# Final normalisation of the late batches: ScalarE square roots, per-batch hand-offs between VectorE and ScalarE, and per-batch output stores

A Trainium2 kernel in raw Bass, reviewed for correctness before it was run.

## The reference

~~~python
import numpy as np
import jax
import jax.numpy as jnp
def _softmax(x, axis=-1):
    return jax.nn.softmax(x, axis=axis)
def _gelu(x):
    return jax.nn.gelu(x, approximate=True)
def _silu(x):
    return jax.nn.silu(x)
def _sigmoid(x):
    return jax.nn.sigmoid(x)
def _layernorm(x, axis=-1, eps=1e-05):
    m = jnp.mean(x, axis=axis, keepdims=True)
    v = jnp.var(x, axis=axis, keepdims=True)
    return (x - m) / jnp.sqrt(v + eps)
def _scatter_add(tgt, idx, src, axis=0):
    return tgt.at[idx].add(src)
def _segment_sum(src, seg, n):
    return jax.ops.segment_sum(src, seg, n)
kernel_name = 'mk_seq_postln_d1_jaxref_r8_83b021'
def setup_inputs(seed: int=0):
    np.random.seed(seed)
    _w = jnp.asarray
    def _L0_attn_setup():
        import jax, jax.numpy as jnp
        import numpy as np
        B, S, D = (4, 256, 128)
        def _xavier(key, shape):
            bound = float(np.sqrt(6.0 / (shape[0] + shape[1])))
            return jax.random.uniform(key, shape, dtype=jnp.float32, minval=-bound, maxval=bound)
        key = jax.random.key(seed)
        k0, k1, k2, k3 = jax.random.split(key, 4)
        return {'embeddings': jax.random.normal(k0, (B, S, D), dtype=jnp.float32), 'W_Q': _xavier(k1, (D, D)), 'W_K': _xavier(k2, (D, D)), 'W_V': _xavier(k3, (D, D))}
    _L0_attn_in = _L0_attn_setup()
    def _L0_ffn_setup():
        import jax, jax.numpy as jnp
        import numpy as np
        TOP_K = 2
        TEMP = 0.9
        EPS = 1e-05
        B, S, D, F, E = (2, 256, 128, 512, 8)
        def _moe_forward(x, gate_w, gate_b, w1, b1, w2, b2, ln_g, ln_b):
            logits = (x @ gate_w + gate_b) / TEMP
            topk_vals, topk_idx = jax.lax.top_k(logits, TOP_K)
            keep = jax.nn.one_hot(topk_idx, E, dtype=jnp.bool_).any(-2)
            masked = jnp.where(keep, logits, -jnp.inf)
            gate_probs = jax.nn.softmax(masked, axis=-1)
            h = jnp.einsum('bsd,edf->bsef', x, w1) + b1
            h = jax.nn.gelu(h, approximate=False)
            expert_out = jnp.einsum('bsef,efd->bsed', h, w2) + b2
            out = jnp.einsum('bse,bsed->bsd', gate_probs, expert_out)
            mu = out.mean(-1, keepdims=True)
            var = out.var(-1, keepdims=True)
            out = (out - mu) / jnp.sqrt(var + EPS) * ln_g + ln_b
            return out
        key = jax.random.key(seed)
        ks = jax.random.split(key, 4)
        scale_in = 1.0 / np.sqrt(D)
        scale_ff = 1.0 / np.sqrt(F)
        return {'x': jax.random.normal(ks[0], (B, S, D), jnp.float32), 'gate_w': jax.random.normal(ks[1], (D, E), jnp.float32) * scale_in, 'gate_b': jnp.zeros((E,), jnp.float32), 'w1': jax.random.normal(ks[2], (E, D, F), jnp.float32) * scale_in, 'b1': jnp.zeros((E, F), jnp.float32), 'w2': jax.random.normal(ks[3], (E, F, D), jnp.float32) * scale_ff, 'b2': jnp.zeros((E, D), jnp.float32), 'ln_g': jnp.ones((D,), jnp.float32), 'ln_b': jnp.zeros((D,), jnp.float32)}
    _L0_ffn_in = _L0_ffn_setup()
    _d = {'L0_attn_embeddings': _L0_attn_in['embeddings'], 'L0_attn_W_Q': _L0_attn_in['W_Q'], 'L0_attn_W_K': _L0_attn_in['W_K'], 'L0_attn_W_V': _L0_attn_in['W_V'], 'L0_ffn_gate_w': _L0_ffn_in['gate_w'], 'L0_ffn_gate_b': _L0_ffn_in['gate_b'], 'L0_ffn_w1': _L0_ffn_in['w1'], 'L0_ffn_b1': _L0_ffn_in['b1'], 'L0_ffn_w2': _L0_ffn_in['w2'], 'L0_ffn_b2': _L0_ffn_in['b2'], 'L0_ffn_ln_g': _L0_ffn_in['ln_g'], 'L0_ffn_ln_b': _L0_ffn_in['ln_b']}
    _x0 = _d['L0_attn_embeddings']
    _d['L0_attn_embeddings'] = jax.random.normal(jax.random.fold_in(jax.random.key(seed), 1), (8, 512, 128), dtype=_x0.dtype)
    del _x0
    return _d
def reference(L0_attn_embeddings, L0_attn_W_Q, L0_attn_W_K, L0_attn_W_V, L0_ffn_gate_w, L0_ffn_gate_b, L0_ffn_w1, L0_ffn_b1, L0_ffn_w2, L0_ffn_b2, L0_ffn_ln_g, L0_ffn_ln_b):
    def _L0_attn_ref(embeddings, W_Q, W_K, W_V):
        import jax, jax.numpy as jnp
        import numpy as np
        B, S, D = (4, 256, 128)
        def _xavier(key, shape):
            bound = float(np.sqrt(6.0 / (shape[0] + shape[1])))
            return jax.random.uniform(key, shape, dtype=jnp.float32, minval=-bound, maxval=bound)
        _, seq_len, d = embeddings.shape
        Q = embeddings @ W_Q
        K = embeddings @ W_K
        V = embeddings @ W_V
        scale = 1.0 / jnp.sqrt(jnp.float32(d))
        scores = jnp.einsum('bqd,bkd->bqk', Q, K) * scale
        causal = jnp.tril(jnp.ones((seq_len, seq_len), dtype=bool))
        scores = jnp.where(causal[None, :, :], scores, -jnp.inf)
        probs = jax.nn.softmax(scores, axis=-1)
        return jnp.einsum('bqk,bkd->bqd', probs, V)
    def _L0_ffn_ref(x, gate_w, gate_b, w1, b1, w2, b2, ln_g, ln_b):
        import jax, jax.numpy as jnp
        import numpy as np
        TOP_K = 2
        TEMP = 0.9
        EPS = 1e-05
        B, S, D, F, E = (2, 256, 128, 512, 8)
        def _moe_forward(x, gate_w, gate_b, w1, b1, w2, b2, ln_g, ln_b):
            logits = (x @ gate_w + gate_b) / TEMP
            topk_vals, topk_idx = jax.lax.top_k(logits, TOP_K)
            keep = jax.nn.one_hot(topk_idx, E, dtype=jnp.bool_).any(-2)
            masked = jnp.where(keep, logits, -jnp.inf)
            gate_probs = jax.nn.softmax(masked, axis=-1)
            h = jnp.einsum('bsd,edf->bsef', x, w1) + b1
            h = jax.nn.gelu(h, approximate=False)
            expert_out = jnp.einsum('bsef,efd->bsed', h, w2) + b2
            out = jnp.einsum('bse,bsed->bsd', gate_probs, expert_out)
            mu = out.mean(-1, keepdims=True)
            var = out.var(-1, keepdims=True)
            out = (out - mu) / jnp.sqrt(var + EPS) * ln_g + ln_b
            return out
        return _moe_forward(x, gate_w, gate_b, w1, b1, w2, b2, ln_g, ln_b)
    x = L0_attn_embeddings
    x = _layernorm(x + _L0_attn_ref(x, L0_attn_W_Q, L0_attn_W_K, L0_attn_W_V), axis=-1)
    x = _layernorm(x + _L0_ffn_ref(x, L0_ffn_gate_w, L0_ffn_gate_b, L0_ffn_w1, L0_ffn_b1, L0_ffn_w2, L0_ffn_b2, L0_ffn_ln_g, L0_ffn_ln_b), axis=-1)
    return x
_drawn_inputs = setup_inputs
def setup_inputs(seed=0):
    import zlib
    import numpy as np
    out = dict(_drawn_inputs(seed))
    spreads = {'L0_ffn_gate_b': (0.0, 0.1),
     'L0_ffn_b1': (0.0, 0.1),
     'L0_ffn_b2': (0.0, 0.1),
     'L0_ffn_ln_g': (1.0, 0.2),
     'L0_ffn_ln_b': (0.0, 0.1)}
    factors = {}
    for name, (base, spread) in spreads.items():
        noise = np.random.default_rng([zlib.crc32(name.encode()), seed]).standard_normal(out[name].shape)
        drawn = base * np.exp(spread * noise) if base else spread * noise
        out[name] = jnp.asarray(drawn.astype(out[name].dtype))
    for name, factor in factors.items():
        out[name] = (out[name] * factor).astype(out[name].dtype)
    return out
~~~

## The kernel before

This version passed the check below.

Parts that the change does not touch are left out, as marked.

~~~python
from contextlib import ExitStack
import concourse.bass as bass
from concourse import mybir
F32 = mybir.dt.float32
F16 = mybir.dt.float16
BF16 = mybir.dt.bfloat16
I32 = mybir.dt.int32
U32 = mybir.dt.uint32
U8 = mybir.dt.uint8
ALU = mybir.AluOpType
ACT = mybir.ActivationFunctionType
AX = mybir.AxisListType
P = 128
FIRST = 4
UNROLL = 8
LAG = 4
W1_LAG = 3
AHEAD = 3
W1_AHEAD = 2
PAUSE = 200
TEMPERATURE = 0.9
EPS = 1e-5
BSCALE = 64.0
MASKED = -1e30
RSQRT_MAGIC = float(0x5F3759DF)
def moe_block(nc, emb, W_Q, W_K, W_V, gate_w, gate_b, w1, b1, w2, b2, ln_g, ln_b, out):
    B, S, D = emb.shape
    E, _, F = w1.shape
    TB = S // P
    NT = B * TB
    N = NT * P
    FC = F // P
    TOPK = 2
    SCALE = float(D) ** -0.5
    assert D == P and TB == 4 and E == 8
    PARTS = (4, 6, 7, 8)
    NP = len(PARTS)
    REGION = N + P
    SLOTS = REGION * E + (E - 1) * P
    J = N * TOPK // P + E - 1
    FULL = FIRST * TB * TOPK - (E - 1)
    WHOLE = [b * TB * TOPK + E - 1 for b in PARTS]
    REST = J - FULL
    BODIES = -(-J // UNROLL)
    LAST = J - (BODIES - 1) * UNROLL
    BOUND = FULL // UNROLL
    BLOCKS = 2 * E - 1
    ROW = D + 2
    GATE, BACK = D, D + 1
    slots = nc.dram_tensor("slots", [SLOTS, ROW], F32, kind="Internal").ap()
    returned = nc.dram_tensor("returned", [TOPK * N + BLOCKS * P, D], F32, kind="Internal").ap()
    ctx = ExitStack()
    with ctx:
        def sb(name, shape, dt=F32):
            return ctx.enter_context(nc.sbuf_tensor(name, shape, dt))
        def sem(name):
            return ctx.enter_context(nc.semaphore(name))
        ident = sb("ident", [P, P])
        ident_b = sb("ident_b", [P, P], BF16)
        mask = sb("mask", [P, P], BF16)
        before = sb("before", [P, P], F16)
        ones_h = sb("ones_h", [P, P], F16)
        ones = sb("ones", [P, NP * E])
        unused = sb("unused", [P, 1])
        pause_out = sb("pause_out", [1, PAUSE])
        expert_id = sb("expert_id", [P, E])
        first_place = sb("first_place", [P, E])
        tile_start = sb("tile_start", [1, REST])
        x = sb("x", [P, NT, D])
        wq, wk, wv = (sb(n, [P, D]) for n in ("wq", "wk", "wv"))
        wqkT = sb("wqkT", [P, 2 * D])
        mqk = sb("mqk", [P, D])
        xT = sb("xT", [P, S])
        gT = sb("gT", [P, S])
        v = sb("v", [P, TB, D])
        OFF = [P * i * (i + 1) // 2 for i in range(TB + 1)]
# ... lines 77 to 124 left out
        LO = 32
        b1_rows = sb("b1_rows", [E * FC, P])
        b1_cols = sb("b1_cols", [P, E * FC])
        bias_f = sb("bias_f", [LO + E, D])
        bias_t = sb("bias_t", [LO + E, D], F16)
        bias = sb("bias", [P, D], F16)
        RING = 4
        w1_now = sb("w1_now", [P, UNROLL, F])
        slot_x = sb("slot_x", [P, UNROLL, ROW])
        slot_back = sb("slot_back", [P, J], U32)
        slot_gate = sb("slot_gate", [P, 2 * UNROLL])
        slot_xT = sb("slot_xT", [P, RING, P])
        h = sb("h", [P, RING, F])
        Y_RING = 16
        y = x[:, 0:Y_RING, :]
        SETS = [(0, 4 * TB), (4 * TB, 7 * TB), (7 * TB, 8 * TB)]
        pair = sb("pair", [P, TOPK, NT, D])
        sum_stats = sb("sum_stats", [P, NT, 6])
        sum_moments = sb("sum_moments", [P, NT, 2])
        sum_var, sum_tmp = sb("sum_var", [P, NT]), sb("sum_tmp", [P, NT])
        sum_rstd, sum_shift = sb("sum_rstd", [P, NT]), sb("sum_shift", [P, NT])
        bank = [ctx.enter_context(nc.psum_tensor(f"bank{i}", [P, 512], F32)) for i in range(8)]
        A0, A1, S01, S2, S3, T0, T1, O = bank
        score = [S01[:, 0:P], S01[:, P:3 * P], S2[:, 0:3 * P], S3[:, 0:4 * P]]
        ps_of_step = (O, A0, T0, T1)
        psH_first, psH = (S2, S3, S01, S2, S3, S01, S2, S3), (S01, S2, S3, A1)
        def psT(s):
            return ps_of_step[(s - AHEAD) % 4][:, 0:P]
        def psY(s):
            return ps_of_step[(s + LAG) % 4][:, P:P + D]
        prefix_psum = A1[:, P:P + (TB + 1) * E]
        const_ready = sem("const_ready")
# ... lines 157 to 180 left out
        emptied = sem("emptied")
        bias_loaded, bias_ready = sem("bias_loaded"), sem("bias_ready")
        b1_psum, b1_ready = sem("b1_psum"), sem("b1_ready")
        slot_loaded = [sem(f"slot_loaded{s}") for s in range(UNROLL)]
        slot_read = sem("slot_read")
        wait_held = sem("wait_held")
        w1_ready = sem("w1_ready")
        w1_loaded = [sem(f"w1_loaded{s}") for s in range(UNROLL)]
        first_psum, step_done = sem("first_psum"), sem("step_done")
        slotT_ready, h_ready, y_ready = sem("slotT_ready"), sem("h_ready"), sem("y_ready")
        y_returned = [sem(f"y_returned{s}") for s in range(Y_RING)]
        pair_loaded = [sem(f"pair_loaded{b}") for b in range(B)]
        moments_ready = [sem(f"moments_ready{n}") for n in range(len(SETS))]
        normed = [sem(f"normed{n}") for n in range(len(SETS))]
        res_ready = [sem(f"res_ready{n}") for n in range(len(SETS))]
        stored = sem("stored")
        NCONST, FIRST_CONST = 13 + B, 4
        UNITS = 3
        UNIT = [(0, 1), (2,), (3,)]
        block = ctx.enter_context(nc.Block())
        def xn(t):
            return rows[:, 0, t, 0:D]
        def returns_to(end):
            return [16 * len(range(s, end, Y_RING)) for s in range(Y_RING)]
        LOAD_AT = {b: WHOLE[0] + 14 + b for b in range(4)} | {b: WHOLE[1] + 10 + b for b in (4, 5)}
        LN_B_AT = WHOLE[0] - 3
        HEAD_AT, TAIL_AT, UNITS_A_TILE = 49, 59, 2
        NORM_AT = ((0, 0, 57), (0, 1, 69))
        LAST_ACT = TB // 2
        ORDER = ((0, 0), (0, 1), (1, 0), (1, 1), (2, 0), (2, 1))
        def units(n, tail):
            return (4 if tail else 3) * (SETS[n][1] - SETS[n][0]) // TB + 3
        @block.sync
        def _(sp):
            emb_t = emb.rearrange("b (t p) d -> b p t d", p=P)
            def load_x(b):
                sp.dma_start(x[:, b * TB:(b + 1) * TB, :], emb_t[b]).then_inc(x_loaded[b], 16)
            def copy_rows(b):
                tiles = slice(b * TB, (b + 1) * TB)
                sp.wait_ge(xn_ready, b + 1)
                sp.dma_start(rows[:, 1, tiles, 0:D], rows[:, 0, tiles, 0:D]).then_inc(rows_copied[b], 16)
            def fill_pads(e, at):
                sp.dma_start(slots[bass.ds(at, P), :], empty[:, e, :]).then_inc(padded_out, 16)
            def pad_rows():
                _, at = nc.values_load_multi_w_load_instructions(
                    pad_at[0:1, :], engines=[mybir.EngineType.SP], min_val=0, max_val=SLOTS - P,
                    skip_runtime_bounds_check_because="a region has room for a tile behind its last row")
                return at
            def tile_rows(first, n):
                _, at = nc.values_load_multi_w_load_instructions(
# ... lines 231 to 238 left out
            def load_w1(j, e):
                sp.wait_ge(step_done, j - UNROLL + 1)
                sp.dma_start(w1_now[:, j % UNROLL, :], w1[bass.ds(e, 1)].rearrange("a p f -> (a p) f")).then_inc(w1_loaded[j % UNROLL], 16)
            def load_slots(s, at):
                sp.dma_start(slot_x[:, s, :], slots[bass.ds(at, P), :]).then_inc(slot_loaded[s], 16)
            def load_pair(b):
                for k in range(TOPK):
                    sp.dma_start(pair[:, k, b * TB:(b + 1) * TB, :],
                                 returned[k * N + b * S:k * N + (b + 1) * S, :].rearrange("(p t) d -> p t d", p=P)).then_inc(pair_loaded[b], 16)
            def wait_whole(n):
                for r, done in enumerate(returns_to(WHOLE[n])):
                    sp.wait_ge(y_returned[r], done)
            load_x(0)
            sp.dma_start(wq[:], W_Q).then_inc(w_loaded, 16)
# ... lines 253 to 256 left out
            sp.dma_start(gw[:], gate_w).then_inc(gate_loaded, 16)
            sp.dma_start(gb[:], gate_b.rearrange("(a e) -> a e", a=1).broadcast_to([P, E])).then_inc(gate_loaded, 16)
            load_x(2)
            for r in (0, LO):
# ... lines 261 to 263 left out
            for row, src in ((lng, ln_g), (lnb, ln_b)):
                sp.dma_start(row[:], src.rearrange("(a e) -> a e", a=1).broadcast_to([P, D])).then_inc(small_loaded, 16)
            for e in range(E):
                sp.dma_start(w1_all[:, e, :], w1[e]).then_inc(ew_loaded, 16)
# ... lines 268 to 274 left out
            first_rows = tile_rows(0, UNROLL)
            sp.wait_ge(dispatched[0], 16 * TOPK * FIRST * TB)
            for s, at in enumerate(first_rows):
                if s == AHEAD + 1:
# ... lines 279 to 281 left out
            def body(i):
# ... lines 283 to 287 left out
                for s in range(tiles):
# ... lines 289 to 291 left out
                    if isinstance(i, int) and j == FULL:
                        sp.wait_ge(dispatched[1], 16 * TOPK * (B - FIRST) * TB)
                        sp.wait_ge(padded_out, 16 * E)
                        sp.wait_ge(emptied, 16)
# ... lines 296 to 298 left out
                    for b, at_j in LOAD_AT.items():
                        if isinstance(i, int) and j == at_j:
                            if b in (0, FIRST):
                                wait_whole(0 if b < FIRST else 1)
                            load_pair(b)
            for i in range(1, BOUND):
                body(i)
            sp.wait_ge(numbers_ready, 2)
            for e, at in enumerate(pad_rows()):
                fill_pads(e, at)
            for i in range(BOUND, BODIES):
                body(i)
            for k, e in enumerate(tile_experts(J - W1_LAG, W1_LAG)):
                load_w1(J - W1_LAG + k, e)
            wait_whole(2)
            load_pair(B - 2)
            wait_whole(3)
            load_pair(B - 1)
            out_p = out.rearrange("b (t p) d -> p (b t) d", p=P)
            for n, (t0, t1) in enumerate(SETS):
                sp.wait_ge(res_ready[n], (t1 - t0) // 2)
                sp.dma_start(out_p[:, t0:t1, :], pair[:, 1, t0:t1, :]).then_inc(stored, 16)
            sp.wait_ge(stored, 16 * len(SETS))
        @block.tensor
        def _(pe):
            def transpose_x(b):
                pe.wait_ge(x_loaded[b], 16)
                if b:
                    pe.wait_ge(v_ready, b)
                for t in range(TB):
                    m = nc.tensor.transpose(A0[:, t * P:(t + 1) * P], x[:, b * TB + t, :], ident[:])
                m.then_inc(xT_psum, 1)
            def project_g(b):
                pe.wait_ge(xT_ready, b + 1)
                nc.tensor.matmul(A0[:], mqk[:], xT[:], start=True, stop=True).then_inc(g_psum, 1)
            def project_v(b):
                pe.wait_ge(g_ready, b + 1)
                for t in range(TB):
                    m = nc.tensor.matmul(A0[:, t * P:(t + 1) * P], xT[:, t * P:(t + 1) * P], wv[:], start=True, stop=True)
                m.then_inc(v_psum, 1)
            def scores(b):
# ... lines 340 to 437 left out
            pe.wait_ge(wT_ready, 1)
            nc.tensor.matmul(A1[:, 2 * P:3 * P], wqkT[:, 0:P], wqkT[:, P:2 * P], start=True, stop=True).then_inc(m_psum, 1)
            pe.wait_ge(m_ready, 1)
            project_g(0)
# ... lines 442 to 478 left out
            def expert_numbers(first, n):
# ... lines 480 to 482 left out
                return [(pe.snap(k * (4 * FC * D)), pe.snap(k * (2 * P))) for k in e]
            def body(i, first=False, late=False, last=False):
                tiles = LAST if last else UNROLL
                e = expert_numbers(i * UNROLL, tiles)
# ... lines 487 to 515 left out
        def _(act):
            def copy_g(b):
                act.wait_ge(g_psum, b + 1)
                nc.scalar.activation(gT[:], A0[:], ACT.Copy).then_inc(g_ready, 1)
            def copy_v(b):
                act.wait_ge(v_psum, b + 1)
                nc.scalar.activation(v[:].rearrange("p t d -> p (t d)"), A0[:], ACT.Copy).then_inc(v_ready, 1)
            def copy_xnT(b):
                act.wait_ge(xnT_psum, b + 1)
                nc.scalar.activation(xnT[:], A1[:], ACT.Copy).then_inc(xnT_ready, 1)
            def copy_probsT(b, u):
                act.wait_ge(pT_psum, b * UNITS + (u + 1))
                a, n = OFF[UNIT[u][0]], OFF[UNIT[u][-1] + 1] - OFF[UNIT[u][0]]
                nc.scalar.activation(probsT[:, a:a + n], (T0, T1, T0)[u][:, 0:n], ACT.Copy).then_inc(pT_ready, 1)
            def normalise_x(b):
                act.wait_ge(rstd_ready, b + 1)
                for t in range(TB):
                    m = nc.scalar.activation(xn(b * TB + t), z[:, t, :], ACT.Identity, bias=shift[:, t:t + 1], scale=rstd[:, t:t + 1])
                m.then_inc(xn_ready, 1)
            def exponentials(b):
                for u in range(UNITS):
                    act.wait_ge(negmax_ready, b * UNITS + (u + 1))
                    for i in UNIT[u]:
                        col = slice(b * TB + i, b * TB + i + 1)
# ... lines 540 to 542 left out
            def copy_xT(b):
                act.wait_ge(xT_psum, b + 1)
                nc.scalar.activation(xT[:], A0[:], ACT.Copy).then_inc(xT_ready, 1)
            def gate_tanh(b):
                tiles = slice(b * TB, (b + 1) * TB)
                act.wait_ge(gap_ready, b + 1)
                nc.scalar.activation(egap[:, tiles], gap[:, tiles], ACT.Tanh, scale=0.5 / TEMPERATURE).then_inc(egap_ready, 1)
            def step(b):
                if b < B - 1:
# ... lines 552 to 567 left out
                if b < B - 1:
                    copy_v(b + 1)
            act.wait_ge(ones_ready, 1)
            nc.scalar.activation(egap[:, 0:1], ones[:, 0:1], ACT.Exp)
            act.wait_ge(wT_psum, 1)
            nc.scalar.activation(wqkT[:], A1[:, 0:2 * P], ACT.Copy).then_inc(wT_ready, 1)
            act.wait_ge(m_psum, 1)
            nc.scalar.activation(mqk[:], A1[:, 2 * P:3 * P], ACT.Copy, scale=SCALE).then_inc(m_ready, 1)
            copy_xT(0)
            copy_g(0)
# ... lines 578 to 581 left out
            def expert_numbers(first, n):
                _, e = nc.values_load_multi_w_load_instructions(expert_of[0:1, bass.ds(first, n)],
                                                                engines=[mybir.EngineType.Activation], min_val=0, max_val=E - 1,
                                                                skip_runtime_bounds_check_because="table_link() computes 0 .. E - 1")
                return e
            def take_w1(s, e):
                nc.scalar.activation(w1_now[:, s % UNROLL, :], w1_all[:, bass.ds(e, 1), :].rearrange("p a f -> p (a f)"),
                                     ACT.Copy).then_inc(w1_ready, 1)
            def gelu(j, s, first):
                act.wait_ge(step_done, j + 1)
                bank_ = psH_first[s] if isinstance(j, int) and j < UNROLL else psH[s % 4]
                for c in range(FC):
                    cols = slice(c * P, (c + 1) * P)
                    m = nc.scalar.activation(h[:, s % RING, cols], bank_[:, cols], ACT.Gelu,
                                             bias=b1_cols[:, c:][:, bass.ds(first, 1)])
                m.then_inc(h_ready, 1)
            def normalise(n, second, first, end):
                t0 = SETS[n][0]
                act.wait_ge(moments_ready[n], second + 1)
                for t in range(t0 + first, t0 + end, 2):
                    for k in (t, t + 1):
                        m = nc.scalar.activation(pair[:, 1, k, :], pair[:, 0, k, :], ACT.Identity,
                                                 bias=sum_shift[:, k:k + 1], scale=sum_rstd[:, k:k + 1])
                    m.then_inc(res_ready[n] if second else normed[n], 1)
            def body(i, first=False, last=False):
                tiles = LAST if last else UNROLL
                late = isinstance(i, int) and i >= BOUND
                n = tiles + W1_AHEAD if not isinstance(i, int) or i < BOUND - 1 else tiles
                e = expert_numbers(i * UNROLL + LAG, n)
                for s in range(tiles):
                    if not late and s + W1_AHEAD < n:
                        take_w1(s + W1_AHEAD, e[s + W1_AHEAD])
                    gelu(i * UNROLL + s, s, act.snap(e[s] * FC))
                    if first and s == 0:
                        normalise_x(B - 1)
                    if first and s == 2:
                        copy_xnT(B - 1)
                    if first and s == 4:
                        gate_tanh(B - 1)
                    if isinstance(i, int):
                        for k, second, at in NORM_AT:
                            t = 2 * (i * UNROLL + s - at)
                            if 0 <= t < SETS[k][1] - SETS[k][0]:
                                normalise(k, second, t, t + 2)
            act.wait_ge(ew_loaded, 16 * 2 * E)
            act.wait_ge(b1_ready, 1)
            act.wait_ge(numbers_ready, 1)
            for s, e in enumerate(expert_numbers(LAG, W1_AHEAD)):
                take_w1(s, e)
            nc.scalar.activation(unused[:], ones[:, 0:1], ACT.Gelu)
            gate_tanh(B - 2)
            body(0, first=True)
            with act.Fori(1, BOUND - 1) as i:
                body(i)
            for i in range(BOUND - 1, BODIES):
                if i == BOUND:
                    act.wait_ge(numbers_ready, 2)
                body(i, last=(i == BODIES - 1))
            normalise(0, 1, 2 * (J - 69), 12)
            normalise(1, 0, 0, 12)
            normalise(0, 1, 12, 16)
            normalise(2, 0, 0, TB)
            normalise(1, 1, 0, 12)
            normalise(2, 1, 0, LAST_ACT)
        @block.vector
        def _(dve):
            vec = nc.vector
            def maxima(b, u):
                dve.wait_ge(scores_psum, b * UNITS + (u + 1))
                for i in UNIT[u]:
                    m = vec.reduce_max(negmax[:, b * TB + i:b * TB + i + 1], score[i], AX.X, negate=True)
                m.then_inc(negmax_ready, 1)
            def residual(b):
                dve.wait_ge(attn_psum, b + 1)
                vec.reciprocal(rinv[:], rowsum[:, b * TB:(b + 1) * TB])
                dve.drain()
                if b:
                    dve.wait_ge(xn_ready, b)
                for t in range(TB):
                    m = vec.scalar_tensor_tensor(out=z[:, t, :], in0=O[:, t * P:(t + 1) * P], scalar=rinv[:, t:t + 1],
                                                 in1=x[:, b * TB + t, :], op0=ALU.mult, op1=ALU.add)
                m.then_inc(attn_read, 1)
            def rsqrt_step(i, r, variance, tmp):
# ... lines 665 to 681 left out
            def copy_slots(j, s):
# ... lines 683 to 688 left out
                vec.tensor_copy(slot_xT[:, s % RING, :], psT(s)).then_inc(slotT_ready, 1)
            def norm_and_choose(b, norm=True, choose=True, route=None, table=False):
                c = b - 1
                ctiles, buf = slice(c * TB, (c + 1) * TB), c % 2
# ... lines 693 to 698 left out
                if choose:
                    dve.wait_ge(logits_psum, b)
                    vec.tensor_tensor(logits[:], A1[:, 0:TB * E].rearrange("p (t e) -> p t e", t=TB),
                                      gb[:].rearrange("p (a e) -> p a e", a=1).broadcast_to([P, TB, E]), ALU.add).then_inc(logits_read, 1)
                dve.drain()
                if table:
# ... lines 705 to 720 left out
                if choose:
                    for t in range(TB):
                        vec.max_index(topi[:, t, :], top[:, t, :], logits[:, t, :])
                    vec.tensor_tensor(gap[:, ctiles].rearrange("p (t a) -> p t a", a=1), top[:, :, 1:2], top[:, :, 0:1],
                                      ALU.subtract).then_inc(gap_ready, 1)
                dve.drain()
                if table:
# ... lines 728 to 740 left out
                if choose:
                    if not norm:
                        dve.drain()
                    vec.tensor_tensor(both[:, buf, 0:TB, :], chosen[:, buf, 0, :, :], chosen[:, buf, 1, :, :], ALU.add).then_inc(both_ready, 1)
                if norm:
                    for i in range(2, 8):
# ... lines 747 to 751 left out
                    vec.scalar_tensor_tensor(out=shift[:].rearrange("p (t a) -> p t a", a=1), in0=moments[:, :, 0:1], scalar=-1.0,
                                             in1=rstd[:].rearrange("p (t a) -> p t a", a=1), op0=ALU.mult, op1=ALU.mult).then_inc(rstd_ready, 1)
            ROUTE_LINKS = 4
            def route_link(b, q):
                tiles, buf = slice(b * TB, (b + 1) * TB), b % 2
                so_far = running[:, buf, :] if b else first_place[:]
                if q == 0:
                    dve.wait_ge(route_psum, b + 1)
                    vec.tensor_tensor(place[:].rearrange("p (t e) -> p t e", e=E),
                                      prefix_psum[:, 0:TB * E].rearrange("p (t e) -> p t e", e=E),
                                      so_far.rearrange("p (a e) -> p a e", a=1).broadcast_to([P, TB, E]), ALU.add)
                    vec.tensor_tensor(running[:, 1 - buf, :], prefix_psum[:, TB * E:], so_far, ALU.add).then_inc(route_read, 1)
                elif q == 1:
                    if b + 1 in PARTS:
# ... lines 766 to 773 left out
                else:
                    vec.tensor_copy(slot_of[:, b, :], slot_f[:])
                    vec.tensor_scalar(rows[:, 1, tiles, GATE], egap[:, tiles], 0.5, 0.5, ALU.mult, ALU.add).then_inc(dispatch_ready, 1)
            ONE_EXPERT = 65536.0
            def tiles_by(n, m):
                return tile_start[:, 0:n].rearrange("p (t a) -> p t a", a=1).broadcast_to([1, n, m])
            def by_tiles(row, n, m):
                return row.rearrange("p (a e) -> p a e", a=1).broadcast_to([1, n, m])
            def split_found(first, n):
# ... lines 783 to 844 left out
            def step(b):
# ... lines 846 to 857 left out
                if b == B - 1:
                    for s in range(AHEAD):
                        copy_slots(s, s)
                norm_and_choose(b, choose=b > 1, route=0 if b == 1 else None, table=b - 2 == FIRST - 1)
            def split_biases():
                dve.wait_ge(bias_loaded, 32)
                low = slice(LO, LO + E)
                vec.tensor_scalar(bias_f[low, :], bias_f[low, :], BSCALE, None, ALU.mult).then_inc(bias_ready, 1)
                vec.tensor_scalar(bias[0:E, :], bias_f[0:E, :], BSCALE, None, ALU.mult).then_inc(bias_ready, 1)
                dve.wait_ge(bias_ready, 2)
                vec.tensor_copy(bias_t[low, :], bias_f[low, :]).then_inc(bias_ready, 1)
                dve.wait_ge(bias_ready, 3)
                vec.tensor_tensor(bias[low, :], bias_f[low, :], bias_t[low, :], ALU.subtract).then_inc(bias_ready, 2)
            vec.memset(both[:], 0.0)
            vec.memset(part_at[:, NP * E:NP * E + 1], float(REGION * E))
            vec.memset(expert_up[:, :, 0:E - 1], ONE_EXPERT)
            vec.memset(expert_up[:, :, E - 1:E], -(E - 1) * ONE_EXPERT)
            vec.memset(ones[:], 1.0).then_inc(ones_ready, 1)
            dve.wait_ge(ones_ready, 1)
            for u in range(UNITS):
                maxima(0, u)
            dve.wait_ge(const_ready, NCONST)
            split_biases()
            dve.wait_ge(b1_psum, 1)
            vec.tensor_copy(b1_cols[:], A1[:, 0:E * FC]).then_inc(b1_ready, 1)
            step(0)
            dve.wait_ge(gate_loaded, 32)
            for b in range(1, B):
                step(b)
            def weigh(i, s):
                dve.wait_ge(step_done, i * UNROLL + (s + LAG + 1))
                j = i * UNROLL + s
                if j >= Y_RING:
                    dve.wait_ge(y_returned[j % Y_RING], 16 * (j // Y_RING))
                vec.tensor_scalar(y[:, j % Y_RING, :], psY(s), slot_gate[:, j % (2 * UNROLL):j % (2 * UNROLL) + 1], None, ALU.mult).then_inc(y_ready, 1)
            def set_rstd(n, third):
                t0, t1 = SETS[n]
                rstd_, var_, tmp_ = sum_rstd[:, t0:t1], sum_var[:, t0:t1], sum_tmp[:, t0:t1]
                one = "p (t a) -> p t a"
                if third == 0:
                    vec.tensor_scalar(var_.rearrange(one, a=1), sum_moments[:, t0:t1, 1:2], EPS, None, ALU.add)
                    dve.drain()
                for q in ((0, 1), (2, 3, 4), (5, 6, 7))[third]:
                    rsqrt_step(q, rstd_, var_, tmp_)
                    dve.drain()
                if third == 2:
                    vec.scalar_tensor_tensor(out=sum_shift[:, t0:t1].rearrange(one, a=1), in0=sum_moments[:, t0:t1, 0:1],
                                             scalar=-1.0, in1=sum_rstd[:, t0:t1].rearrange(one, a=1),
                                             op0=ALU.mult, op1=ALU.mult).then_inc(moments_ready[n], 1)
            def final_unit(n, tail, q):
                t0, t1 = SETS[n]
                each = 4 if tail else 3
                piece, what = divmod(q, each)
                b = t0 // TB + piece
                tiles = slice(b * TB, (b + 1) * TB)
                dve.drain()
                if q >= units(n, tail) - 3:
                    set_rstd(n, q - (units(n, tail) - 3))
                elif tail and what == 0:
                    dve.wait_ge(normed[n], (piece + 1) * TB // 2)
                    z_ = pair[:, 1, tiles, :]
                    vec.tensor_tensor(z_, z_, lng[:].rearrange("p (a d) -> p a d", a=1).broadcast_to([P, TB, D]), ALU.mult)
                elif tail and what == 1:
                    vec.tensor_tensor(pair[:, 0, tiles, :], pair[:, 1, tiles, :], rows[:, 0, tiles, 0:D], ALU.add)
                elif what == 0:
                    dve.wait_ge(pair_loaded[b], 16 * TOPK)
                    vec.tensor_tensor(pair[:, 0, tiles, :], pair[:, 0, tiles, :], pair[:, 1, tiles, :], ALU.add)
                elif what == each - 2:
                    for t in range(b * TB, (b + 1) * TB):
                        vec.bn_stats(sum_stats[:, t, :], pair[:, 0, t, :])
                else:
                    for t in range(b * TB, (b + 1) * TB):
                        vec.bn_aggr(sum_moments[:, t, :], sum_stats[:, t, :])
            HEAD_UNITS = units(0, 0)
            def final_units(first, end):
                done = 0
                for n, tail in ORDER:
                    for q in range(units(n, tail)):
                        if first <= done + q < end:
                            final_unit(n, tail, q)
                    done += units(n, tail)
            def last_outputs():
                dve.drain()
                t0, t1 = SETS[-1]
                for t in range(t0 + LAST_ACT, t1):
                    m = vec.tensor_scalar(pair[:, 1, t, :], pair[:, 0, t, :], sum_rstd[:, t:t + 1], sum_shift[:, t:t + 1],
                                          ALU.mult, ALU.add)
                m.then_inc(res_ready[-1], (t1 - t0 - LAST_ACT) // 2)
            def body(i, first=False, last=False):
                for s in range(LAST if last else UNROLL):
                    if not last or s + AHEAD < LAST:
                        copy_slots(i * UNROLL + s + AHEAD, s + AHEAD)
                    if s >= LAG:
                        weigh(i, s - LAG)
                    elif not first:
                        weigh(i - 1, s - LAG + UNROLL)
                    if first and s == 3:
                        norm_and_choose(B, norm=False)
                    if first and s in (6, 7):
                        for q in (2 * s - 12, 2 * s - 11):
                            dve.drain()
                            route_link(B - 1, q)
                    if isinstance(i, int) and i == 1:
# ... lines 961 to 964 left out
                    if j == LN_B_AT:
                        dve.wait_ge(small_loaded, 32)
                        dve.wait_ge(dispatched[0], 16 * TOPK * FIRST * TB)
                        dve.wait_ge(dispatched[1], 16 * TOPK * (B - FIRST) * TB)
                    if LN_B_AT <= j < LN_B_AT + B:
                        add_ln_b(j - LN_B_AT)
                    if isinstance(i, int):
                        if HEAD_AT <= j < TAIL_AT:
                            u = (j - HEAD_AT) * UNITS_A_TILE
                            final_units(u, min(u + UNITS_A_TILE, HEAD_UNITS))
                        elif j >= TAIL_AT:
                            u = HEAD_UNITS + (j - TAIL_AT) * UNITS_A_TILE
                            final_units(u, u + UNITS_A_TILE)
            for q in range(ROUTE_LINKS):
                dve.drain()
                route_link(B - 2, q)
            body(0, first=True)
            for i in range(1, BODIES):
                body(i, last=(i == BODIES - 1))
            for j in range(J - LAG, J):
                weigh(j // UNROLL, j % UNROLL)
            final_units(HEAD_UNITS + (J - TAIL_AT) * UNITS_A_TILE, sum(units(n, tail) for n, tail in ORDER))
            last_outputs()
        @block.gpsimd
        def _(pool):
            made = sem("made")
            paused = sem("paused")
            g_ = nc.gpsimd
            g_.memset(ident[:], 0.0).then_inc(made, 1)
            g_.memset(mask[:], 0.0).then_inc(made, 1)
            pool.wait_ge(made, 2)
            g_.affine_select(out=ident[:], in_=ident[:], compare_op=ALU.not_equal, fill=1.0, base=0,
                             pattern=[[-1, P]], channel_multiplier=1).then_inc(const_ready, 1)
            g_.affine_select(out=mask[:], in_=mask[:], compare_op=ALU.is_ge, fill=MASKED, base=0,
                             pattern=[[-1, P]], channel_multiplier=1).then_inc(const_ready, 1)
# ... lines 1000 to 1009 left out
            for b in range(B):
                g_.iota(rows[:, :, b * TB:(b + 1) * TB, BACK], [[N, TOPK], [1, TB]], base=b * S, channel_multiplier=TB,
                        allow_small_or_imprecise_dtypes=True).then_inc(const_ready, 1)
            g_.memset(expert_of[:], 0).then_inc(const_ready, 1)
            g_.memset(bias[:], 0.0).then_inc(const_ready, 1)
            g_.memset(empty[:], 0.0).then_inc(made, 1)
            g_.memset(by_expert[:], 0.0).then_inc(made, 1)
            pool.wait_ge(made, 4)
            g_.iota(empty[:, :, BACK], [[P, BLOCKS]], base=TOPK * N, channel_multiplier=1,
                    allow_small_or_imprecise_dtypes=True).then_inc(const_ready, 1)
            hot = by_expert[:].rearrange("p (e m) -> p e m", e=E)
            g_.affine_select(out=hot, in_=hot, compare_op=ALU.not_equal, fill=1.0 / BSCALE, base=0,
# ... lines 1022 to 1025 left out
            RETURNS_AHEAD = 3
# ... lines 1027 to 1029 left out
            def dispatch(b, t):
                for k in range(TOPK):
                    pause((b * TB + t) * TOPK + k + 1 + (RETURNS_AHEAD if b == B - 1 else 0))
                    c = k * TB + t
                    g_.indirect_dma_start(slots, bass.IndirectOffsetOnAxis(ap=slot_of[:, b, c:c + 1], axis=0),
                                          rows[:, k, b * TB + t, :], None).then_inc(dispatched[0 if b < FIRST else 1], 16)
            def give_back(j):
                if j < J - 4:
                    pause(NT * TOPK + j + 1 if j >= RETURNS_AHEAD else NT * TOPK - TB * TOPK + j + 1)
                pool.wait_ge(y_ready, j + 1)
                g_.indirect_dma_start(returned, bass.IndirectOffsetOnAxis(ap=slot_back[:, j:j + 1], axis=0),
                                      y[:, j % Y_RING, :], None).then_inc(y_returned[j % Y_RING], 16)
            for b in range(B):
                if b == B - 1:
# ... lines 1044 to 1051 left out
_INS = ["L0_attn_embeddings", "L0_attn_W_Q", "L0_attn_W_K", "L0_attn_W_V", "L0_ffn_gate_w", "L0_ffn_gate_b",
        "L0_ffn_w1", "L0_ffn_b1", "L0_ffn_w2", "L0_ffn_b2", "L0_ffn_ln_g", "L0_ffn_ln_b"]
def kernel(**inputs):
# ... lines 1055 to 1060 left out
    for name in _INS:
        a = _np.ascontiguousarray(inputs[name])
        arrays[f"in_{name}_dram"] = a
        args.append(nc.dram_tensor(f"in_{name}_dram", a.shape, _mybir.dt.from_np(a.dtype), kind="ExternalInput").ap())
    shape = arrays["in_L0_attn_embeddings_dram"].shape
    args.append(nc.dram_tensor("out_0_dram", shape, _mybir.dt.float32, kind="ExternalOutput").ap())
# ... lines 1067 to 1070 left out
~~~

## The change

The change shortens the tail after the last expert tile. Batches 0 to 3 keep the Newton reciprocal square root inside the main loop. Batches 4 to 7 instead take their standard deviation with a ScalarE `Sqrt` and a VectorE `reciprocal`, staggered batch by batch so that both engines stay busy. Batches 4 and 7 apply the first layernorm on VectorE by centring and scaling by `lng` while a root is taken (for batch 4 that of batch 6, for batch 7 its own); batches 5 and 6 take its scale and shift on ScalarE. Each late batch is stored as soon as it is finished.

~~~diff
--- before.py
+++ after.py
@@ -60,8 +60,9 @@
         mask = sb("mask", [P, P], BF16)
         before = sb("before", [P, P], F16)
         ones_h = sb("ones_h", [P, P], F16)
         ones = sb("ones", [P, NP * E])
+        eps = sb("eps", [P, 1])
         unused = sb("unused", [P, 1])
         pause_out = sb("pause_out", [1, PAUSE])
         expert_id = sb("expert_id", [P, E])
         first_place = sb("first_place", [P, E])
@@ -136,9 +137,9 @@
         slot_xT = sb("slot_xT", [P, RING, P])
         h = sb("h", [P, RING, F])
         Y_RING = 16
         y = x[:, 0:Y_RING, :]
-        SETS = [(0, 4 * TB), (4 * TB, 7 * TB), (7 * TB, 8 * TB)]
+        EARLY = 4 * TB
         pair = sb("pair", [P, TOPK, NT, D])
         sum_stats = sb("sum_stats", [P, NT, 6])
         sum_moments = sb("sum_moments", [P, NT, 2])
         sum_var, sum_tmp = sb("sum_var", [P, NT]), sb("sum_tmp", [P, NT])
@@ -189,11 +190,12 @@
         first_psum, step_done = sem("first_psum"), sem("step_done")
         slotT_ready, h_ready, y_ready = sem("slotT_ready"), sem("h_ready"), sem("y_ready")
         y_returned = [sem(f"y_returned{s}") for s in range(Y_RING)]
         pair_loaded = [sem(f"pair_loaded{b}") for b in range(B)]
-        moments_ready = [sem(f"moments_ready{n}") for n in range(len(SETS))]
-        normed = [sem(f"normed{n}") for n in range(len(SETS))]
-        res_ready = [sem(f"res_ready{n}") for n in range(len(SETS))]
+        moments_ready, normed, res_ready = sem("moments_ready"), sem("normed"), sem("res_ready")
+        aggregated, rooted, scaled = sem("aggregated"), sem("rooted"), sem("scaled")
+        late_normed = {b: sem(f"late_normed{b}") for b in (5, 6)}
+        late_ready = {b: sem(f"late_ready{b}") for b in (4, 5, 6, 7)}
         stored = sem("stored")
         NCONST, FIRST_CONST = 13 + B, 4
         UNITS = 3
         UNIT = [(0, 1), (2,), (3,)]
@@ -204,13 +206,15 @@
             return [16 * len(range(s, end, Y_RING)) for s in range(Y_RING)]
         LOAD_AT = {b: WHOLE[0] + 14 + b for b in range(4)} | {b: WHOLE[1] + 10 + b for b in (4, 5)}
         LN_B_AT = WHOLE[0] - 3
         HEAD_AT, TAIL_AT, UNITS_A_TILE = 49, 59, 2
-        NORM_AT = ((0, 0, 57), (0, 1, 69))
+        NORM_AT = ((0, 57), (1, 69))
         LAST_ACT = TB // 2
-        ORDER = ((0, 0), (0, 1), (1, 0), (1, 1), (2, 0), (2, 1))
-        def units(n, tail):
-            return (4 if tail else 3) * (SETS[n][1] - SETS[n][0]) // TB + 3
+        ROOTS = ((4, 6), (6, 7), (4, 5), (5, 6), (7, 8), (7, 8), (6, 7))
+        def root_tiles(r):
+            return slice(ROOTS[r][0] * TB, ROOTS[r][1] * TB)
+        def units(tail):
+            return (4 if tail else 3) * EARLY // TB + 3
         @block.sync
         def _(sp):
             emb_t = emb.rearrange("b (t p) d -> b p t d", p=P)
             def load_x(b):
@@ -314,12 +318,14 @@
             load_pair(B - 2)
             wait_whole(3)
             load_pair(B - 1)
             out_p = out.rearrange("b (t p) d -> p (b t) d", p=P)
-            for n, (t0, t1) in enumerate(SETS):
-                sp.wait_ge(res_ready[n], (t1 - t0) // 2)
-                sp.dma_start(out_p[:, t0:t1, :], pair[:, 1, t0:t1, :]).then_inc(stored, 16)
-            sp.wait_ge(stored, 16 * len(SETS))
+            sp.wait_ge(res_ready, EARLY // 2)
+            sp.dma_start(out_p[:, 0:EARLY, :], pair[:, 1, 0:EARLY, :]).then_inc(stored, 16)
+            for b, parts in ((4, 1), (5, 1), (7, 1), (6, 2)):
+                sp.wait_ge(late_ready[b], parts)
+                sp.dma_start(out_p[:, b * TB:(b + 1) * TB, :], pair[:, 1, b * TB:(b + 1) * TB, :]).then_inc(stored, 16)
+            sp.wait_ge(stored, 16 * 5)
         @block.tensor
         def _(pe):
             def transpose_x(b):
                 pe.wait_ge(x_loaded[b], 16)
@@ -594,16 +600,26 @@
                     cols = slice(c * P, (c + 1) * P)
                     m = nc.scalar.activation(h[:, s % RING, cols], bank_[:, cols], ACT.Gelu,
                                              bias=b1_cols[:, c:][:, bass.ds(first, 1)])
                 m.then_inc(h_ready, 1)
-            def normalise(n, second, first, end):
-                t0 = SETS[n][0]
-                act.wait_ge(moments_ready[n], second + 1)
-                for t in range(t0 + first, t0 + end, 2):
-                    for k in (t, t + 1):
-                        m = nc.scalar.activation(pair[:, 1, k, :], pair[:, 0, k, :], ACT.Identity,
-                                                 bias=sum_shift[:, k:k + 1], scale=sum_rstd[:, k:k + 1])
-                    m.then_inc(res_ready[n] if second else normed[n], 1)
+            def scale_and_shift(k):
+                return nc.scalar.activation(pair[:, 1, k, :], pair[:, 0, k, :], ACT.Identity,
+                                            bias=sum_shift[:, k:k + 1], scale=sum_rstd[:, k:k + 1])
+            def normalise(second, first, end):
+                act.wait_ge(moments_ready, second + 1)
+                for t in range(first, end, 2):
+                    scale_and_shift(t)
+                    scale_and_shift(t + 1).then_inc(res_ready if second else normed, 1)
+            def take_root(r):
+                act.wait_ge(aggregated, r + 1)
+                tiles = root_tiles(r)
+                nc.scalar.activation(sum_var[:, tiles].rearrange("p (t a) -> p t a", a=1), sum_moments[:, tiles, 1:2],
+                                     ACT.Sqrt, bias=eps[:]).then_inc(rooted, 1)
+            def normalise_late(b, r, done, n=TB):
+                act.wait_ge(scaled, r + 1)
+                for k in range(b * TB, b * TB + n):
+                    m = scale_and_shift(k)
+                m.then_inc(done, 1)
             def body(i, first=False, last=False):
                 tiles = LAST if last else UNROLL
                 late = isinstance(i, int) and i >= BOUND
                 n = tiles + W1_AHEAD if not isinstance(i, int) or i < BOUND - 1 else tiles
@@ -618,12 +634,12 @@
                         copy_xnT(B - 1)
                     if first and s == 4:
                         gate_tanh(B - 1)
                     if isinstance(i, int):
-                        for k, second, at in NORM_AT:
+                        for second, at in NORM_AT:
                             t = 2 * (i * UNROLL + s - at)
-                            if 0 <= t < SETS[k][1] - SETS[k][0]:
-                                normalise(k, second, t, t + 2)
+                            if 0 <= t < EARLY:
+                                normalise(second, t, t + 2)
             act.wait_ge(ew_loaded, 16 * 2 * E)
             act.wait_ge(b1_ready, 1)
             act.wait_ge(numbers_ready, 1)
             for s, e in enumerate(expert_numbers(LAG, W1_AHEAD)):
@@ -636,14 +652,23 @@
             for i in range(BOUND - 1, BODIES):
                 if i == BOUND:
                     act.wait_ge(numbers_ready, 2)
                 body(i, last=(i == BODIES - 1))
-            normalise(0, 1, 2 * (J - 69), 12)
-            normalise(1, 0, 0, 12)
-            normalise(0, 1, 12, 16)
-            normalise(2, 0, 0, TB)
-            normalise(1, 1, 0, 12)
-            normalise(2, 1, 0, LAST_ACT)
+            nc.scalar.activation(unused[:], ones[:, 0:1], ACT.Sqrt)
+            normalise(1, 2 * (J - 69), EARLY)
+            take_root(0)
+            take_root(1)
+            normalise_late(5, 0, late_normed[5])
+            normalise_late(6, 1, late_normed[6])
+            take_root(2)
+            normalise_late(4, 2, late_ready[4])
+            take_root(3)
+            take_root(4)
+            normalise_late(5, 3, late_ready[5])
+            take_root(5)
+            normalise_late(7, 5, late_ready[7])
+            take_root(6)
+            normalise_late(6, 6, late_ready[6], LAST_ACT)
         @block.vector
         def _(dve):
             vec = nc.vector
             def maxima(b, u):
@@ -871,8 +896,9 @@
             vec.memset(both[:], 0.0)
             vec.memset(part_at[:, NP * E:NP * E + 1], float(REGION * E))
             vec.memset(expert_up[:, :, 0:E - 1], ONE_EXPERT)
             vec.memset(expert_up[:, :, E - 1:E], -(E - 1) * ONE_EXPERT)
+            vec.memset(eps[:], EPS)
             vec.memset(ones[:], 1.0).then_inc(ones_ready, 1)
             dve.wait_ge(ones_ready, 1)
             for u in range(UNITS):
                 maxima(0, u)
@@ -889,61 +915,136 @@
                 j = i * UNROLL + s
                 if j >= Y_RING:
                     dve.wait_ge(y_returned[j % Y_RING], 16 * (j // Y_RING))
                 vec.tensor_scalar(y[:, j % Y_RING, :], psY(s), slot_gate[:, j % (2 * UNROLL):j % (2 * UNROLL) + 1], None, ALU.mult).then_inc(y_ready, 1)
-            def set_rstd(n, third):
-                t0, t1 = SETS[n]
-                rstd_, var_, tmp_ = sum_rstd[:, t0:t1], sum_var[:, t0:t1], sum_tmp[:, t0:t1]
-                one = "p (t a) -> p t a"
+            one = "p (t a) -> p t a"
+            def over(row, n):
+                return row[:].rearrange("p (a d) -> p a d", a=1).broadcast_to([P, n, D])
+            def minus_mean_times_rstd(tiles):
+                return vec.scalar_tensor_tensor(out=sum_shift[:, tiles].rearrange(one, a=1), in0=sum_moments[:, tiles, 0:1],
+                                                scalar=-1.0, in1=sum_rstd[:, tiles].rearrange(one, a=1),
+                                                op0=ALU.mult, op1=ALU.mult)
+            def set_rstd(third):
+                tiles = slice(0, EARLY)
+                rstd_, var_, tmp_ = sum_rstd[:, tiles], sum_var[:, tiles], sum_tmp[:, tiles]
                 if third == 0:
-                    vec.tensor_scalar(var_.rearrange(one, a=1), sum_moments[:, t0:t1, 1:2], EPS, None, ALU.add)
+                    vec.tensor_scalar(var_.rearrange(one, a=1), sum_moments[:, tiles, 1:2], EPS, None, ALU.add)
                     dve.drain()
                 for q in ((0, 1), (2, 3, 4), (5, 6, 7))[third]:
                     rsqrt_step(q, rstd_, var_, tmp_)
                     dve.drain()
                 if third == 2:
-                    vec.scalar_tensor_tensor(out=sum_shift[:, t0:t1].rearrange(one, a=1), in0=sum_moments[:, t0:t1, 0:1],
-                                             scalar=-1.0, in1=sum_rstd[:, t0:t1].rearrange(one, a=1),
-                                             op0=ALU.mult, op1=ALU.mult).then_inc(moments_ready[n], 1)
-            def final_unit(n, tail, q):
-                t0, t1 = SETS[n]
+                    minus_mean_times_rstd(tiles).then_inc(moments_ready, 1)
+            def add_pair(b):
+                tiles = slice(b * TB, (b + 1) * TB)
+                dve.wait_ge(pair_loaded[b], 16 * TOPK)
+                vec.tensor_tensor(pair[:, 0, tiles, :], pair[:, 0, tiles, :], pair[:, 1, tiles, :], ALU.add)
+            def take_stats(b):
+                for t in range(b * TB, (b + 1) * TB):
+                    vec.bn_stats(sum_stats[:, t, :], pair[:, 0, t, :])
+            def aggregate(b):
+                for t in range(b * TB, (b + 1) * TB):
+                    m = vec.bn_aggr(sum_moments[:, t, :], sum_stats[:, t, :])
+                return m
+            def times_g(b):
+                z_ = pair[:, 1, b * TB:(b + 1) * TB, :]
+                vec.tensor_tensor(z_, z_, over(lng, TB), ALU.mult)
+            def plus_x(b):
+                tiles = slice(b * TB, (b + 1) * TB)
+                vec.tensor_tensor(pair[:, 0, tiles, :], pair[:, 1, tiles, :], rows[:, 0, tiles, 0:D], ALU.add)
+            def final_unit(tail, q):
                 each = 4 if tail else 3
-                piece, what = divmod(q, each)
-                b = t0 // TB + piece
-                tiles = slice(b * TB, (b + 1) * TB)
-                dve.drain()
-                if q >= units(n, tail) - 3:
-                    set_rstd(n, q - (units(n, tail) - 3))
+                b, what = divmod(q, each)
+                dve.drain()
+                if q >= units(tail) - 3:
+                    set_rstd(q - (units(tail) - 3))
                 elif tail and what == 0:
-                    dve.wait_ge(normed[n], (piece + 1) * TB // 2)
-                    z_ = pair[:, 1, tiles, :]
-                    vec.tensor_tensor(z_, z_, lng[:].rearrange("p (a d) -> p a d", a=1).broadcast_to([P, TB, D]), ALU.mult)
+                    dve.wait_ge(normed, (b + 1) * TB // 2)
+                    times_g(b)
                 elif tail and what == 1:
-                    vec.tensor_tensor(pair[:, 0, tiles, :], pair[:, 1, tiles, :], rows[:, 0, tiles, 0:D], ALU.add)
+                    plus_x(b)
                 elif what == 0:
-                    dve.wait_ge(pair_loaded[b], 16 * TOPK)
-                    vec.tensor_tensor(pair[:, 0, tiles, :], pair[:, 0, tiles, :], pair[:, 1, tiles, :], ALU.add)
+                    add_pair(b)
                 elif what == each - 2:
-                    for t in range(b * TB, (b + 1) * TB):
-                        vec.bn_stats(sum_stats[:, t, :], pair[:, 0, t, :])
+                    take_stats(b)
                 else:
-                    for t in range(b * TB, (b + 1) * TB):
-                        vec.bn_aggr(sum_moments[:, t, :], sum_stats[:, t, :])
-            HEAD_UNITS = units(0, 0)
+                    aggregate(b)
+            HEAD_UNITS = units(0)
             def final_units(first, end):
                 done = 0
-                for n, tail in ORDER:
-                    for q in range(units(n, tail)):
+                for tail in (0, 1):
+                    for q in range(units(tail)):
                         if first <= done + q < end:
-                            final_unit(n, tail, q)
-                    done += units(n, tail)
-            def last_outputs():
-                dve.drain()
-                t0, t1 = SETS[-1]
-                for t in range(t0 + LAST_ACT, t1):
+                            final_unit(tail, q)
+                    done += units(tail)
+                for q, (what, b) in enumerate(((add_pair, 4), (take_stats, 4), (aggregate, 4), (add_pair, 5), (take_stats, 5))):
+                    if first <= done + q < end:
+                        dve.drain()
+                        what(b)
+            def finish_root(r, shifted=True):
+                tiles = root_tiles(r)
+                dve.wait_ge(rooted, r + 1)
+                m = vec.reciprocal(sum_rstd[:, tiles], sum_var[:, tiles])
+                if shifted:
+                    dve.drain()
+                    m = minus_mean_times_rstd(tiles)
+                m.then_inc(scaled, 1)
+            def centre_times_g(b):
+                for t in range(b * TB, (b + 1) * TB):
+                    vec.scalar_tensor_tensor(out=pair[:, 1, t, :], in0=pair[:, 0, t, :], scalar=sum_moments[:, t, 0:1],
+                                             in1=lng[:], op0=ALU.subtract, op1=ALU.mult)
+            def times_rstd_plus_x(b):
+                for t in range(b * TB, (b + 1) * TB):
+                    vec.scalar_tensor_tensor(out=pair[:, 0, t, :], in0=pair[:, 1, t, :], scalar=sum_rstd[:, t:t + 1],
+                                             in1=rows[:, 0, t, 0:D], op0=ALU.mult, op1=ALU.add)
+            def second_stats(b):
+                dve.drain()
+                take_stats(b)
+                dve.drain()
+                aggregate(b).then_inc(aggregated, 1)
+            def scale_first(b):
+                dve.wait_ge(late_normed[b], 1)
+                times_g(b)
+                dve.drain()
+                plus_x(b)
+            def last_steps():
+                dve.drain()
+                aggregate(5).then_inc(aggregated, 1)
+                add_pair(6)
+                dve.drain()
+                take_stats(6)
+                finish_root(0)
+                dve.drain()
+                aggregate(6).then_inc(aggregated, 1)
+                centre_times_g(4)
+                finish_root(1)
+                dve.drain()
+                times_rstd_plus_x(4)
+                second_stats(4)
+                scale_first(5)
+                finish_root(2)
+                second_stats(5)
+                add_pair(7)
+                dve.drain()
+                take_stats(7)
+                finish_root(3)
+                dve.drain()
+                aggregate(7).then_inc(aggregated, 1)
+                dve.drain()
+                centre_times_g(7)
+                finish_root(4, shifted=False)
+                dve.drain()
+                times_rstd_plus_x(7)
+                second_stats(7)
+                scale_first(6)
+                finish_root(5)
+                second_stats(6)
+                finish_root(6)
+                dve.drain()
+                for t in range(6 * TB + LAST_ACT, 7 * TB):
                     m = vec.tensor_scalar(pair[:, 1, t, :], pair[:, 0, t, :], sum_rstd[:, t:t + 1], sum_shift[:, t:t + 1],
                                           ALU.mult, ALU.add)
-                m.then_inc(res_ready[-1], (t1 - t0 - LAST_ACT) // 2)
+                m.then_inc(late_ready[6], 1)
             def body(i, first=False, last=False):
                 for s in range(LAST if last else UNROLL):
                     if not last or s + AHEAD < LAST:
                         copy_slots(i * UNROLL + s + AHEAD, s + AHEAD)
@@ -982,10 +1083,9 @@
             for i in range(1, BODIES):
                 body(i, last=(i == BODIES - 1))
             for j in range(J - LAG, J):
                 weigh(j // UNROLL, j % UNROLL)
-            final_units(HEAD_UNITS + (J - TAIL_AT) * UNITS_A_TILE, sum(units(n, tail) for n, tail in ORDER))
-            last_outputs()
+            last_steps()
         @block.gpsimd
         def _(pool):
             made = sem("made")
             paused = sem("paused")
~~~

## The check

The check is the build for the chip, then a run in the instruction-level simulator with its race detector on. The run must end, and the outputs must be finite and agree with the reference within bounds. The ways it can end:

A. it passes
B. a data race: two accesses to the same memory (SBUF, PSUM or DRAM) that nothing orders, a PSUM bank conflict among them
C. a semaphore race: a wait that different increments can meet, or an increment or clear that is not ordered with a wait and can change what the wait sees
D. deadlock or hang: instructions wait on each other for ever, whether the build finds the cycle, the simulator stops, or the run times out
E. NaN or inf turns up in an output or on the way
F. wrong values: finite, but they differ from the reference by more than the check allows
G. a read of memory that was never written or still holds another tile's data, or an access out of bounds
H. the build refuses the kernel: no space, an operand or instruction that the hardware rules do not allow, or a check of the builder such as low-precision accumulation
I. the chip stops the program with an error

## The review, before the run

Constants: J = 71, BODIES = 9, LAST = 7, WHOLE = [39, 55, 63, 71], EARLY = 16 tiles.

**Work inside the loop.** `units(0)` is 15 and `units(1)` is 19. Tiles j = 59..70 issue units 15..38, which is 19 tail units and exactly the five extras (`add_pair` 4 to `take_stats` 5). None is dropped or run twice. Batch 4's `add_pair` stays at j = 68 and batch 5's at j = 70, where the old ORDER had them, so the waits on `pair_loaded` are unchanged.

**Early ScalarE work.** j = 69 and 70 cover t = 0..3, and `normalise(1, 2 * (J - 69), EARLY)` covers 4..15. That gives 8 increments of `res_ready` against `EARLY // 2` = 8.

**Counts of the three hand-off semaphores, the riskiest part.** VectorE raises `aggregated` for batches 5 (with 4 already done), 6, 4, 5, 7, 7, 6. ROOTS lists (4,6), (6,7), (4,5), (5,6), (7,8), (7,8), (6,7), which is the same order. Both `rooted` and `scaled` reach 7. `finish_root(4, shifted=False)` still raises `scaled`, so `normalise_late(7, 5, ...)` waiting for 6 gets the second root of batch 7.

**Deadlock.**
- ScalarE runs roots 0 and 1, then normalises 5 and 6. Root 1 needs `aggregated` 2, raised after `finish_root(0)`, which needs only root 0.
- Root 2 needs `aggregated` 3. VectorE raises it before it waits on `late_normed[5]`.
- `finish_root(3)` needs root 3, behind `normalise_late(4, 2, ...)`, which needs `scaled` 3, already raised.
- `finish_root(5)` needs root 5, behind `normalise_late(5, 3, ...)`, which needs only `scaled` 4.
- `finish_root(6)` needs root 6, behind `normalise_late(7, 5, ...)`, which needs `scaled` 6 from `finish_root(5)`.
- No cycle is left.

**Reuse between engines.**
- `sum_var`: each second square root waits on an `aggregated` value raised after the reciprocal that read the first.
- `sum_moments`: each second aggregate follows a `finish_root` that waited on the earlier `rooted`.
- `sum_rstd` and `sum_shift` of batches 5 and 6 are rewritten only after `scale_first` has waited on `late_normed`. That wait also covers `plus_x` overwriting `pair[:, 0]`, which ScalarE was reading.
- Batches 4 and 7 are not read by ScalarE until their final `scaled` value.
- While ScalarE writes batch 5 or 6 in `pair[:, 1]`, VectorE writes other tile ranges.

**Dependences within VectorE.** Each read after write has a drain between: add to stats, stats to aggregate, reciprocal to shift, centre to `times_rstd_plus_x`, `times_g` to `plus_x`. `aggregate(6)` is followed at once by `centre_times_g(4)`, which reads only batch 4's moments. The drain inside `finish_root(1)` precedes the read of batch 6's.

**eps.** It is written before `vec.memset(ones[:], 1.0).then_inc(ones_ready, 1)`, and ScalarE waits on `ones_ready` at its start. Increments on the last instruction of a run are used the same way elsewhere, as in `maxima`.

**Stores.** Batches 4, 5 and 7 have one increment each. Batch 6 has one from ScalarE (tiles 24, 25) and one from VectorE (26, 27), against a wait for 2. Five stores give 80, equal to `16 * 5`.

**Shapes and rules.** The square root has [P, t, 1] operands and a [P, 1] bias. All operands are F32 in SBUF starting at partition 0. Three semaphores are added on balance and `eps` takes four bytes a partition; neither should exhaust its space.

**Numerics.** `(y - mean) * g * rstd + (xn + b)` is the same first layernorm. Variance plus EPS is positive. The Trainium skill's ScalarE page gives `Sqrt` a loose table budget but measures a maximum of 58 ULP over [1,2), which is small here. Identity is cheap filler present in every table set, so the interleaved ScalarE work keeps its function available.

The place that deserves the least trust is the chain in `last_steps` against the order of `take_root` and `normalise_late`. One step out of order would pair a root with the wrong batch. Traced in full, it matches.

Chances: A 90%, B 3%, C 1%, D 2%, E 0.5%, F 1.5%, G 0.5%, H 1.3%, I 0.2%.

Forecast: A.

## The result

The version passed the check. It also gave the right result on a Trainium2 chip.

## Why

The version passed the check and gave the right result on a Trainium2 chip. No variant of this change is shown failing, so the slips below are worked out from the code and not run.

**Matching roots to batches.** The hand-off uses three counters, and each wait names its position: `act.wait_ge(aggregated, r + 1)`, `dve.wait_ge(rooted, r + 1)` and `act.wait_ge(scaled, r + 1)`. `last_steps` raises `aggregated` after batches 5, 6, 4, 5, 7, 7 and 6, with batch 4's first moments already made inside the main loop. `ROOTS` has the same order, its first entry `(4, 6)` taking batches 4 and 5 together. Swapping two entries would leave every count right, yet a root could read moments not yet renewed.

**An increment that no wait names.** No wait asks for five on `scaled`, yet `finish_root(4, shifted=False)` still reaches `m.then_inc(scaled, 1)`. Suppose it did not. Then `finish_root(5)` would raise only the fifth `scaled`. On ScalarE, `normalise_late(7, 5, late_ready[7])` stands before `take_root(6)` and would wait for six. On VectorE, `finish_root(6)` comes after `finish_root(5)`, and it alone could raise the sixth, but it waits for the seventh `rooted`, which `take_root(6)` raises. Neither would move.

**Order of the two programs.** ScalarE issues `take_root(0)` and `take_root(1)` before any `normalise_late`. VectorE reaches `finish_root(1)` before `finish_root(2)`. Had ScalarE run `normalise_late(4, 2, ...)` ahead of `take_root(1)`, it would wait for the third `scaled` while VectorE waited at `finish_root(1)` for the second `rooted`.

**Buffers used twice.** For batches 5 and 6 ScalarE reads `pair[:, 0]`, `sum_rstd` and `sum_shift`, and writes `pair[:, 1]`. VectorE later changes all four. `dve.wait_ge(late_normed[b], 1)` opens `scale_first`, ahead of `times_g`, `plus_x` and the second `finish_root` of that batch. Without it, `times_g` could touch tiles that ScalarE was still writing.

`sum_var` goes the other way. ScalarE overwrites a batch's part only after a later `aggregated`. The drain that opens `second_stats` stands after the reciprocal that read the old values.

**Within VectorE.** Dependent steps have a `dve.drain()` between them. `aggregate(6)` is followed directly by `centre_times_g(4)`, which reads no moments but batch 4's. Batch 6's mean is read inside `finish_root(1)`, after the drain there.

**Stores.** `late_ready[6]` has two increments, one from each engine, against `(6, 2)` in the store list. Tiles 24 and 25 come from ScalarE, 26 and 27 from VectorE. `sp.wait_ge(stored, 16 * 5)` asks only for the full total of five stores.

**Numerics.** Batches 4 and 7 compute `(y - mean) * g`, then multiply by `rstd` and add the row that already holds `ln_b`. This equals the first layernorm with the residual row added. `bias=eps[:]` keeps the root's argument positive.

The evidence does not settle how close the outputs came to the bounds, how accurate the square root was in this range, or whether the kernel became faster. No timing is shown.

## On a chip

A simulator pass leaves open whether the chip's `Sqrt` table is the active one, since the Trainium skill's "ScalarE: Activation LUTs" says that a function missing from the active set gives a wrong result with no fault, though a pass of the compiler back end normally puts the needed load in. Nothing shown says whether the race detector also judges two dependent instructions of one engine, which here are kept apart by the `dve.drain()` calls in the code. The chip run gave the right result, so neither harmed the output of that run.

## The review in hindsight

The forecast was right. The step that decided it was the count of the three hand-off semaphores, where the increments of `aggregated` were listed batch by batch and laid beside `ROOTS`. The remark that `finish_root(4, shifted=False)` "still raises `scaled`" closed one possible deadlock.

The deadlock list is not quite complete, although its conclusion holds. It names `late_normed[5]` but leaves out the wait on `late_normed[6]` in `scale_first(6)`, and it skips `finish_root(4)`. Both are safe. `normalise_late(6, 1, late_normed[6])` stands before `take_root(2)`, and `take_root(4)` follows `take_root(3)` directly, needing only the fifth `aggregated`, which VectorE raises before `finish_root(4)`.

The reuse check was sound because it took `sum_var`, `sum_moments`, `sum_rstd` and `pair` one at a time and named the wait for each.

## What to carry to other kernels

When two engines hand work back and forth through shared counters, write both programs as lists and match each wait for n to the n-th increment, by what it stands for as well as by number. A call that skips part of its work must still raise every counter on which the numbers of later waits count that call. For each buffer used a second time, find the wait that shows the other engine has finished with the first use. Within VectorE, check that something separates a result from its reader, since the Trainium skill's "VectorE: DVE Perf Modes" says that the flush after each operation does not make a same-engine read safe.
